# Attention stage: reassigned PSUM banks for the q and k transposes, with their waits, and reordered filler work on the Vector and Scalar engines

A Trainium2 kernel in raw Bass, reviewed for correctness before it was run.

## The reference

~~~python
import numpy as np
import jax
import jax.numpy as jnp
def _softmax(x, axis=-1):
    return jax.nn.softmax(x, axis=axis)
def _gelu(x):
    return jax.nn.gelu(x, approximate=True)
def _silu(x):
    return jax.nn.silu(x)
def _sigmoid(x):
    return jax.nn.sigmoid(x)
def _layernorm(x, axis=-1, eps=1e-05):
    m = jnp.mean(x, axis=axis, keepdims=True)
    v = jnp.var(x, axis=axis, keepdims=True)
    return (x - m) / jnp.sqrt(v + eps)
def _scatter_add(tgt, idx, src, axis=0):
    return tgt.at[idx].add(src)
def _segment_sum(src, seg, n):
    return jax.ops.segment_sum(src, seg, n)
kernel_name = 'mk_xattn_ffn_d1_seqx_r4_145707'
def setup_inputs(seed: int=0):
    np.random.seed(seed)
    _w = jnp.asarray
    def _rec_inputs():
        import jax
        import jax.numpy as jnp
        _rk = jax.random.key(seed)
        x = -7.109e-05 + 0.9999 * jax.random.normal(jax.random.fold_in(_rk, 1), (4, 512, 512), jnp.float32)
        _lenS = 512 - jax.random.randint(jax.random.fold_in(_rk, 7), (4,), 0, max(1, 512 // 4) + 1, jnp.int32)
        _lenS2 = 512 - jax.random.randint(jax.random.fold_in(_rk, 8), (4,), 0, max(1, 512 // 4) + 1, jnp.int32)
        _ctx_2048P = jax.random.normal(jax.random.fold_in(_rk, 11), (4, 16, 512), jnp.float32)
        _ctx_2048c = jax.random.dirichlet(jax.random.fold_in(_rk, 511), 0.3 * jnp.ones((16,), jnp.float32), (4, 512))
        _ctx_2048t = jnp.einsum('bsk,bkd->bsd', _ctx_2048c, _ctx_2048P)
        _ctx_2048t = _ctx_2048t * jax.lax.rsqrt(jnp.mean(jnp.square(_ctx_2048t)) + 1e-12) * 0.953939
        ctx_2048 = -3.05549e-07 + 0.0199987 * (_ctx_2048t + 0.3 * jax.random.normal(jax.random.fold_in(_rk, 611), (4, 512, 512), jnp.float32))
        return (x, ctx_2048)
    x, ctx_2048 = _rec_inputs()
    def _L0_xattn_setup():
        import jax, jax.numpy as jnp
        import numpy as np
        FP8_MAX = 448.0
        ACT_EPS = 0.0001
        W_EPS = 1e-06
        BLK = 128
        def quant_dequant_act_1x128(x):
            E, M, K = x.shape
            xb = x.reshape(E, M, K // BLK, BLK)
            amax = jnp.max(jnp.abs(xb), axis=-1, keepdims=True)
            safe = jnp.maximum(amax, ACT_EPS)
            q = (xb * (FP8_MAX / safe)).astype(jnp.float8_e4m3fn)
            return (q.astype(jnp.float32) * (safe / FP8_MAX)).reshape(E, M, K)
        def quant_dequant_weight_128x128(w):
            E, N, K = w.shape
            wb = w.reshape(E, N // BLK, BLK, K // BLK, BLK)
            amax = jnp.max(jnp.abs(wb), axis=(2, 4), keepdims=True)
            safe = jnp.maximum(amax, W_EPS)
            q = (wb * (FP8_MAX / safe)).astype(jnp.float8_e4m3fn)
            return (q.astype(jnp.float32) * (safe / FP8_MAX)).reshape(E, N, K)
        key = jax.random.key(seed)
        kx, kw = jax.random.split(key)
        E, M, K, N = (8, 1024, 512, 512)
        x = jax.random.normal(kx, (E, M, K), dtype=jnp.float32)
        weight = jax.random.normal(kw, (E, N, K), dtype=jnp.float32) * 0.02
        return {'x': x, 'weight': weight}
    _L0_xattn_all = _L0_xattn_setup()
    _L0_xattn_in = {k: v for k, v in _L0_xattn_all.items() if k in ()}
    del _L0_xattn_all
    def _L0_ffn_setup():
        import jax, jax.numpy as jnp
        import numpy as np
        ROPE_THETA = 1000000.0
        TOP_K = 2
        def rmsnorm(x, w, eps=1e-06):
            xf = x.astype(jnp.float32)
            n = jax.lax.rsqrt(jnp.mean(xf * xf, axis=-1, keepdims=True) + eps)
            return (xf * n).astype(x.dtype) * w
        def rope_tables(seq_len, head_dim):
            freqs = 1.0 / ROPE_THETA ** (jnp.arange(0, head_dim, 2, dtype=jnp.float32) / head_dim)
            t = jnp.arange(seq_len, dtype=jnp.float32)
            f = jnp.outer(t, freqs)
            return (jnp.cos(f), jnp.sin(f))
        def apply_rope(x, cos, sin):
            half = x.shape[-1] // 2
            x1, x2 = (x[..., :half], x[..., half:])
            c = cos[None, None]
            s = sin[None, None]
            return jnp.concatenate([x1 * c - x2 * s, x2 * c + x1 * s], axis=-1)
        key = jax.random.key(seed)
        ks = jax.random.split(key, 8)
        B, S, D = (2, 512, 512)
        Hq, Hkv, hd = (16, 4, 128)
        E, I = (8, 352)
        sc = 0.02
        return {'hidden': jax.random.normal(ks[0], (B, S, D), jnp.float32), 'attn_norm_w': jnp.ones((D,), jnp.float32), 'q_w': jax.random.normal(ks[1], (Hq * hd, D), jnp.float32) * sc, 'k_w': jax.random.normal(ks[2], (Hkv * hd, D), jnp.float32) * sc, 'v_w': jax.random.normal(ks[3], (Hkv * hd, D), jnp.float32) * sc, 'o_w': jax.random.normal(ks[4], (D, Hq * hd), jnp.float32) * sc, 'q_norm_w': jnp.ones((hd,), jnp.float32), 'k_norm_w': jnp.ones((hd,), jnp.float32), 'ffn_norm_w': jnp.ones((D,), jnp.float32), 'gate_w': jax.random.normal(ks[5], (E, D), jnp.float32) * sc, 'wg': jax.random.normal(ks[6], (E, I, D), jnp.float32) * sc, 'wu': jax.random.normal(ks[7], (E, I, D), jnp.float32) * sc, 'wd': jax.random.normal(jax.random.fold_in(key, 99), (E, D, I), jnp.float32) * sc}
    _L0_ffn_all = _L0_ffn_setup()
    _L0_ffn_in = {k: v for k, v in _L0_ffn_all.items() if k in ('attn_norm_w', 'q_w', 'k_w', 'v_w', 'o_w', 'q_norm_w', 'k_norm_w', 'ffn_norm_w', 'gate_w', 'wg', 'wu', 'wd')}
    del _L0_ffn_all
    return {'x': x, 'ctx_2048': ctx_2048, 'L0_ffn_attn_norm_w': _L0_ffn_in['attn_norm_w'], 'L0_ffn_q_w': _L0_ffn_in['q_w'], 'L0_ffn_k_w': _L0_ffn_in['k_w'], 'L0_ffn_v_w': _L0_ffn_in['v_w'], 'L0_ffn_o_w': _L0_ffn_in['o_w'], 'L0_ffn_q_norm_w': _L0_ffn_in['q_norm_w'], 'L0_ffn_k_norm_w': _L0_ffn_in['k_norm_w'], 'L0_ffn_ffn_norm_w': _L0_ffn_in['ffn_norm_w'], 'L0_ffn_gate_w': _L0_ffn_in['gate_w'], 'L0_ffn_wg': _L0_ffn_in['wg'], 'L0_ffn_wu': _L0_ffn_in['wu'], 'L0_ffn_wd': _L0_ffn_in['wd']}
def reference(x, ctx_2048, L0_ffn_attn_norm_w, L0_ffn_q_w, L0_ffn_k_w, L0_ffn_v_w, L0_ffn_o_w, L0_ffn_q_norm_w, L0_ffn_k_norm_w, L0_ffn_ffn_norm_w, L0_ffn_gate_w, L0_ffn_wg, L0_ffn_wu, L0_ffn_wd):
    import jax
    import jax.numpy as jnp
    def _L0_xattn_ref(x, weight):
        import jax, jax.numpy as jnp
        import numpy as np
        FP8_MAX = 448.0
        ACT_EPS = 0.0001
        W_EPS = 1e-06
        BLK = 128
        def quant_dequant_act_1x128(x):
            E, M, K = x.shape
            xb = x.reshape(E, M, K // BLK, BLK)
            amax = jnp.max(jnp.abs(xb), axis=-1, keepdims=True)
            safe = jnp.maximum(amax, ACT_EPS)
            q = (xb * (FP8_MAX / safe)).astype(jnp.float8_e4m3fn)
            return (q.astype(jnp.float32) * (safe / FP8_MAX)).reshape(E, M, K)
        def quant_dequant_weight_128x128(w):
            E, N, K = w.shape
            wb = w.reshape(E, N // BLK, BLK, K // BLK, BLK)
            amax = jnp.max(jnp.abs(wb), axis=(2, 4), keepdims=True)
            safe = jnp.maximum(amax, W_EPS)
            q = (wb * (FP8_MAX / safe)).astype(jnp.float8_e4m3fn)
            return (q.astype(jnp.float32) * (safe / FP8_MAX)).reshape(E, N, K)
        xq = quant_dequant_act_1x128(x)
        wq = quant_dequant_weight_128x128(weight)
        return jnp.einsum('emk,enk->emn', xq, wq)
    def _L0_ffn_ref(hidden, attn_norm_w, q_w, k_w, v_w, o_w, q_norm_w, k_norm_w, ffn_norm_w, gate_w, wg, wu, wd):
        import jax, jax.numpy as jnp
        import numpy as np
        ROPE_THETA = 1000000.0
        TOP_K = 2
        def rmsnorm(x, w, eps=1e-06):
            xf = x.astype(jnp.float32)
            n = jax.lax.rsqrt(jnp.mean(xf * xf, axis=-1, keepdims=True) + eps)
            return (xf * n).astype(x.dtype) * w
        def rope_tables(seq_len, head_dim):
            freqs = 1.0 / ROPE_THETA ** (jnp.arange(0, head_dim, 2, dtype=jnp.float32) / head_dim)
            t = jnp.arange(seq_len, dtype=jnp.float32)
            f = jnp.outer(t, freqs)
            return (jnp.cos(f), jnp.sin(f))
        def apply_rope(x, cos, sin):
            half = x.shape[-1] // 2
            x1, x2 = (x[..., :half], x[..., half:])
            c = cos[None, None]
            s = sin[None, None]
            return jnp.concatenate([x1 * c - x2 * s, x2 * c + x1 * s], axis=-1)
        B, S, D = hidden.shape
        hd = q_norm_w.shape[0]
        Hq = q_w.shape[0] // hd
        Hkv = k_w.shape[0] // hd
        n_rep = Hq // Hkv
        h = rmsnorm(hidden, attn_norm_w)
        q = (h @ q_w.T).reshape(B, S, Hq, hd)
        k = (h @ k_w.T).reshape(B, S, Hkv, hd)
        v = (h @ v_w.T).reshape(B, S, Hkv, hd)
        q = rmsnorm(q, q_norm_w).transpose(0, 2, 1, 3)
        k = rmsnorm(k, k_norm_w).transpose(0, 2, 1, 3)
        v = v.transpose(0, 2, 1, 3)
        cos, sin = rope_tables(S, hd)
        q = apply_rope(q, cos, sin)
        k = apply_rope(k, cos, sin)
        k = jnp.repeat(k, n_rep, axis=1)
        v = jnp.repeat(v, n_rep, axis=1)
        scale = 1.0 / jnp.sqrt(jnp.float32(hd))
        scores = jnp.einsum('bhqd,bhkd->bhqk', q, k) * scale
        causal = jnp.tril(jnp.ones((S, S), bool))
        scores = jnp.where(causal[None, None], scores, jnp.finfo(scores.dtype).min)
        attn = jnp.einsum('bhqk,bhkd->bhqd', jax.nn.softmax(scores, axis=-1), v)
        attn = attn.transpose(0, 2, 1, 3).reshape(B, S, Hq * hd)
        hidden = hidden + attn @ o_w.T
        h2 = rmsnorm(hidden, ffn_norm_w)
        T = B * S
        E = gate_w.shape[0]
        tok = h2.reshape(T, D)
        probs = jax.nn.softmax(tok @ gate_w.T, axis=-1)
        topv, topi = jax.lax.top_k(probs, TOP_K)
        topw = topv / (jnp.sum(topv, axis=-1, keepdims=True) + 1e-09)
        combine = jnp.zeros((T, E), tok.dtype).at[jnp.arange(T)[:, None], topi].set(topw)
        eg = jnp.einsum('td,eid->eti', tok, wg)
        eu = jnp.einsum('td,eid->eti', tok, wu)
        eo = jnp.einsum('eti,edi->etd', jax.nn.silu(eg) * eu, wd)
        moe_out = jnp.einsum('te,etd->td', combine, eo).reshape(B, S, D)
        return hidden + moe_out
    x = x + _L0_xattn_ref(_layernorm(x, axis=-1), ctx_2048)
    x = x + _L0_ffn_ref(_layernorm(x, axis=-1), L0_ffn_attn_norm_w, L0_ffn_q_w, L0_ffn_k_w, L0_ffn_v_w, L0_ffn_o_w, L0_ffn_q_norm_w, L0_ffn_k_norm_w, L0_ffn_ffn_norm_w, L0_ffn_gate_w, L0_ffn_wg, L0_ffn_wu, L0_ffn_wd)
    return x
_drawn_inputs = setup_inputs
def setup_inputs(seed=0):
    import zlib
    import numpy as np
    out = dict(_drawn_inputs(seed))
    spreads = {'L0_ffn_attn_norm_w': (1.0, 0.6),
     'L0_ffn_q_norm_w': (1.0, 0.6),
     'L0_ffn_k_norm_w': (1.0, 0.6),
     'L0_ffn_ffn_norm_w': (1.0, 0.6)}
    factors = {'L0_ffn_gate_w': 4.244, 'L0_ffn_wg': 3.793, 'L0_ffn_wu': 3.727, 'L0_ffn_wd': 3.713}
    for name, (base, spread) in spreads.items():
        noise = np.random.default_rng([zlib.crc32(name.encode()), seed]).standard_normal(out[name].shape)
        drawn = base * np.exp(spread * noise) if base else spread * noise
        out[name] = jnp.asarray(drawn.astype(out[name].dtype))
    for name, factor in factors.items():
        out[name] = (out[name] * factor).astype(out[name].dtype)
    return out
~~~

## The kernel before

This version passed the check below.

Parts that the change does not touch are left out, as marked.

~~~python
import concourse.bass as bass
from concourse import mybir
from contextlib import ExitStack
F32 = mybir.dt.float32
F32R = mybir.dt.float32r
BF16 = mybir.dt.bfloat16
U32 = mybir.dt.uint32
I32 = mybir.dt.int32
ALU = mybir.AluOpType
ACT = mybir.ActivationFunctionType
AX = mybir.AxisListType
B, S, D = 4, 512, 512
P = 128
NT = B * S // P
TT = S // P
KC = D // P
HD = 128
HQ, HKV = 16, 4
G = HQ // HKV
E, I = 8, 352
IC = -(-I // P)
IP = IC * P
FP8_MAX = 448.0
RSQRT_MAGIC = float(0x5F3759DF)
EXPONENT_BITS = 0x7F800000
FP8_LEAST_NORMAL = 2.0 ** -6
FP8_ROUND = 1.5 * 2.0 ** 20
SPLITS = ((0, 0), (0, 1), (1, 0))
# ... lines 29 to 49 left out
def build(nc, x, ctxT, w_attn, wqkvo, qn, kn, cos, sin, w_ffn, gateT, wexp, ident_d, mask_d, ranklow_d, out):
    ctx = ExitStack()
    with ctx:
        acc = ctx.enter_context(nc.sbuf_tensor("acc", [P, NT, D], F32))
        ident = ctx.enter_context(nc.sbuf_tensor("ident", [P, P], F32))
        identb = ctx.enter_context(nc.sbuf_tensor("identb", [P, P], BF16))
        x1_dram = nc.dram_tensor("x1_scratch", (P, NT, D), F32, kind="Internal").ap()
        hT_dram = nc.dram_tensor("hT_scratch", (B, P, 2 * KC * S), F32, kind="Internal").ap()
        quant_projection(nc, x, ctxT, w_attn, ident_d, acc, ident, identb, x1_dram, hT_dram)
        attention(nc, wqkvo, qn, kn, cos, sin, mask_d, acc, ident, identb, hT_dram)
        with ExitStack() as moe:
            tokT = [moe.enter_context(nc.sbuf_tensor(f"tokT_{n}", [P, KC, B * S], F32R)) for n in ("hi", "lo")]
            combine = moe.enter_context(nc.sbuf_tensor("combine", [P, NT, E], F32))
            router(nc, w_ffn, gateT, ranklow_d, acc, ident, tokT, combine, x1_dram)
            experts(nc, wexp, acc, tokT, combine, out)
def quant_projection(nc, x, ctxT, w_attn, ident_d, acc, ident, identb, x1_dram, hT_dram):
    with ExitStack() as ctx:
        def sb(name, shape, dt=F32):
            return ctx.enter_context(nc.sbuf_tensor(name, shape, dt))
        def sem(name):
            return ctx.enter_context(nc.semaphore(name))
# ... lines 71 to 97 left out
        part = [ctx.enter_context(nc.psum_tensor(f"part{i}", [P, S], F32)) for i in range(KC)]
        trq = [ctx.enter_context(nc.psum_tensor(f"trq{i}", [P, KC, P], BF16)) for i in range(2)]
        trh = [ctx.enter_context(nc.psum_tensor(f"trh{i}", [P, S], F32)) for i in range(2)]
# ... lines 101 to 223 left out
                own.chain(nc.vector.tensor_scalar(amax[:, :], amax[:, :], 1e-4, None, ALU.max))
                own.chain(nc.vector.reciprocal(ainv[:, :], amax[:, :]))
                nc.vector.tensor_scalar(ainv[:, :], ainv[:, :], FP8_MAX, None, ALU.mult).then_inc(xhat_ready, 1)
                cblock = cs[:, bass.ds(b * KC, KC), :].rearrange("p c (n k) -> p (c n) k", k=P)
                own.chain(nc.vector.tensor_tensor(cv[:, :].rearrange("p (a k) -> p a k", k=P), cblock,
                                                  cinv[:, bass.ds(b * 16, 16)].unsqueeze(2).broadcast_to([P, 16, P]), ALU.mult))
                own.chain(nc.vector.tensor_scalar(cm[:, :].bitcast(U32), cv[:, :].bitcast(U32), EXPONENT_BITS, None, ALU.bitwise_and))
                nc.vector.tensor_scalar(cm[:, :], cm[:, :], FP8_LEAST_NORMAL, FP8_ROUND, ALU.max, ALU.mult).then_inc(ctx_magic, 1)
                own.chain(nc.vector.tensor_scalar(ascale[:, :], amax[:, :], 1.0 / FP8_MAX, None, ALU.mult))
                for t in range(TT):
                    own.done(nc.vector.tensor_tensor(comb[:, t, :, :], cscale[:, bass.ds(b * 16, 16)].rearrange("p (k n) -> p k n", n=4),
                                                     ascale[:, t * KC:(t + 1) * KC].unsqueeze(2).broadcast_to([P, KC, 4]), ALU.mult))
                for t in range(TT):
                    dve.wait_ge(v_ready, TT * b + t + 1)
                    own.chain(nc.vector.tensor_scalar(m[:, t, :].bitcast(U32), v[:, t, :].bitcast(U32), EXPONENT_BITS, None, ALU.bitwise_and))
                    nc.vector.tensor_scalar(m[:, t, :], m[:, t, :], FP8_LEAST_NORMAL, FP8_ROUND, ALU.max, ALU.mult).then_inc(magic_ready, 1)
                for t in range(TT):
                    for k in range(KC):
                        dve.wait_ge(part_done, TT * KC * b + KC * t + k + 1)
                        if k:
                            dve.wait_ge(part_used, TT * KC * b + KC * t + k)
                        for n in range(4):
                            x1 = xs[:, bass.ds(b * TT + t, 1), n * P:(n + 1) * P].rearrange("p a d -> p (a d)")
                            last = nc.vector.scalar_tensor_tensor(x1, part[k][:, n * P:(n + 1) * P], comb[:, t, k, n:n + 1], x1,
                                                                  ALU.mult, ALU.add)
                        last.then_inc(part_used, 1)
                wait_apart(dve, passed, part_used, TT * KC * (b + 1))
                moments(lambda t: xs[:, bass.ds(b * TT + t, 1), :].rearrange("p a d -> p (a d)"))
                own.chain(nc.vector.tensor_scalar(var[:, :], mv[:, :, 1], 1e-5, None, ALU.add))
                rsqrt(nc, own.chain, rstd[:, :], var[:, :], t1[:, :], t2[:, :])
                for t in range(TT):
                    own.done(nc.vector.tensor_scalar(acc[:, bass.ds(b * TT + t, 1), :].rearrange("p a d -> p (a d)"),
                                                     xs[:, bass.ds(b * TT + t, 1), :].rearrange("p a d -> p (a d)"),
                                                     mv[:, t, 0:1], rstd[:, t:t + 1], ALU.subtract, ALU.mult))
                own.chain(nc.vector.tensor_tensor(t1[:, :], rstd[:, :], rstd[:, :], ALU.mult))
                own.chain(nc.vector.tensor_tensor(var[:, :], t1[:, :], mv[:, :, 1], ALU.mult))
                nc.vector.tensor_scalar(var[:, :], var[:, :], 1e-6, None, ALU.add).then_inc(x1_ready, 1)
                dve.wait_ge(x1_ready, b + 1)
                rsqrt(nc, own.chain, rstd[:, :], var[:, :], t1[:, :], t2[:, :])
                for t in range(TT):
                    nc.vector.tensor_scalar(hn[:, t, :], acc[:, bass.ds(b * TT + t, 1), :].rearrange("p a d -> p (a d)"),
                                            rstd[:, t:t + 1], None, ALU.mult).then_inc(hn_ready, 1)
                for t in range(TT):
                    dve.wait_ge(hi_ready, TT * b + t + 1)
                    for k in range(KC):
                        last = nc.vector.scalar_tensor_tensor(hT[1][:, k, t * P:(t + 1) * P], trh[t % 2][:, k * P:(k + 1) * P],
                                                              wcol[:, k:k + 1], hT[0][:, k, t * P:(t + 1) * P].bitcast(F32),
                                                              ALU.mult, ALU.subtract)
                    last.then_inc(lo_ready, 1)
                assert own.n == per_batch, own.n
LOOP1_STEPS = 75
FILL = {(0, 1): [("u", 4)], (0, 2): [("q", 0)], (0, 3): [("kv", 0), ("q", 1)],
        (1, 1): [("kv", 1)], (1, 2): [("q", 2)], (1, 3): [("kv", 2)],
        (2, 1): [("q", 3)], (2, 2): [("kv", 3)], (2, 3): [("n", 0), ("o", 0)],
        (3, 1): [("o", 1)], (3, 2): [("m", 0), ("o", 2)], (3, 3): [("t", 0), ("t", 1), ("t", 2), ("o", 3), ("t", 3)]}
def attention(nc, wqkvo, qn, kn, cos, sin, mask_d, acc, ident, identb, hT_dram):
    with ExitStack() as ctx:
        def sb(name, shape, dt=F32):
            return ctx.enter_context(nc.sbuf_tensor(name, shape, dt))
        def sem(name):
            return ctx.enter_context(nc.semaphore(name))
        CH = 512
        NCH, RING, QKV = 10, 5, 6
        R = G * HD + HD
        KEYS = [(q + 1) * P for q in range(TT)]
        P_AT = [sum(KEYS[:q]) for q in range(TT)]
        QS = [S - j * P for j in range(TT)]
        PT_AT = [sum(QS[:j]) for j in range(TT)]
        hT = sb("hTb", [P, 2, KC, S], F32R)
        stage = [sb(f"stage{i}", [P, CH]) for i in range(RING)]
        w = [sb(f"w_{n}", [P, NCH * CH], F32R) for n in ("hi", "lo")]
        tab = {(n, f): sb(f"tab_{n}_{f}", [P, TT, HD]) for n in "qk" for f in "cs"}
        rot = [sb(f"rot{i}", [P, R]) for i in range(2)]
        r = sb("r", [P, TT, R])
        qT = [sb(f"qT_{n}", [P, G, S], F32R) for n in ("hi", "lo")]
        kT = [[sb(f"kT{i}_{n}", [P, S], F32R) for n in ("hi", "lo")] for i in range(2)]
        v = [[sb(f"v{i}_{n}", [P, TT, HD], F32R) for n in ("hi", "lo")] for i in range(2)]
        prob = [sb(f"prob{i}", [P, sum(KEYS)]) for i in range(2)]
        pT = [sb(f"pT_{n}", [P, sum(QS)], F32R) for n in ("hi", "lo")]
        aT = [[sb(f"aT{i}_{n}", [P, G, S], F32R) for n in ("hi", "lo")] for i in range(2)]
        mask = sb("mask", [P, P], BF16)
        ssum = sb("ssum", [P, TT, G + 1])
        rn = sb("rn", [P, TT, G + 1])
        n1, n2, n15 = (sb(n, [P, TT * (G + 1)]) for n in ("n1", "n2", "n15"))
        scale = [sb(f"scale{i}", [P, TT, G]) for i in range(2)]
        nscale = [sb(f"nscale{i}", [P, TT, G]) for i in range(2)]
        top, bias = sb("top", [P, G * TT]), sb("bias", [P, G * TT])
        total, rtotal = sb("total", [P, G * TT]), sb("rtotal", [P, G * TT])
        bank = [ctx.enter_context(nc.psum_tensor(f"bank{i}", [P, S], F32)) for i in range(8)]
        SC, PT, PV = 3, 5, 7
        TR = (2, PT, PT + 1, 2, 2)
        const_in, ht_in, mask_ready = sem("const_in2"), sem("ht_in"), sem("mask_ready")
        stage_in = [sem(f"stage_in{i}") for i in range(RING)]
        w_hi, w_split = sem("w_hi"), sem("w_split")
        projq, projkv = sem("projq"), sem("projkv")
        q_squared, kv_squared = sem("q_squared"), sem("kv_squared")
        q_rotated, kv_rotated, rope_added, k_ready = sem("q_rotated"), sem("kv_rotated"), sem("rope_added"), sem("k_ready")
        qk_tr, qk_hi, qk_lo = sem("qk_tr"), sem("qk_hi"), sem("qk_lo")
        scored, biased, exp_done, inverted = sem("scored"), sem("biased"), sem("exp_done"), sem("inverted")
        prob_ready, prob3_ready, norm_seed, norm_done, pool_own = (sem(n) for n in ("prob_ready", "prob3_ready", "norm_seed", "norm_done", "pool_own"))
        pt_tr, pt_hi, pt_lo, pv_step = sem("pt_tr"), sem("pt_hi"), sem("pt_lo"), sem("pv_step")
        at_hi, at_lo, o_done, o_added = sem("at_hi"), sem("at_lo"), sem("o_done"), sem("o_added")
        dve_own = sem("dve_own")
        FREE = {exp_done: 2, pt_lo: 2, pv_step: 4, at_lo: 1, o_added: 8, o_done: 5, projkv: 1, projq: 1, q_rotated: 1,
                q_squared: 1, kv_rotated: 1, kv_squared: 1, rope_added: 2, qk_lo: 1}
        block = ctx.enter_context(nc.Block())
        def wq(i, k):
            return w[i][:, k * CH:(k + 1) * CH]
        def wkv(i, k):
            return w[i][:, G * CH + k * 2 * HD:G * CH + (k + 1) * 2 * HD]
        def wo(i, h):
            return w[i][:, (QKV + h) * CH:(QKV + h + 1) * CH]
        def batches(engine, attend):
            attend(0, 0, True, False)
            with engine.Fori(0, HKV - 1) as g:
                for b in range(1, B):
                    attend(g, b, False, False)
                attend(g + 1, 0, False, False)
            for b in range(1, B):
                attend(HKV - 1, b, False, b == B - 1)
        def fill(h, place, handlers, first, last):
            for kind, i in FILL.get((h, place), ()):
                if kind in handlers and not (first and kind == "o") and not (last and kind not in "ou"):
                    handlers[kind](i)
        @block.sync
        def _(sp):
            def load(g, c, slot):
                src = wqkvo[g, c, :, :] if isinstance(g, int) else wqkvo[bass.ds(g, 1), c, :, :].rearrange("g p n -> (g p) n")
                sp.dma_start(stage[slot][:, :], src).then_inc(stage_in[slot], 16)
            def load_group(g, chunks):
                for i in chunks:
                    sp.wait_ge(w_split, NCH * g + QKV + i - RING + 1)
                    load(g if i < NCH - QKV else g + 1, (QKV + i) % NCH, (QKV + i) % RING)
            for i, (norm, table) in enumerate(((qn, cos), (kn, sin))):
                sp.dma_start(prob[i][:, 0:HD], norm.rearrange("(a d) -> a d", a=1).broadcast_to([P, HD])).then_inc(const_in, 16)
                sp.dma_start(prob[i][:, 256:256 + TT * HD // 2], table).then_inc(const_in, 16)
            sp.dma_start(prob[0][:, 1024:1024 + P], mask_d).then_inc(const_in, 16)
            for s in range(QKV):
                if s >= RING:
                    sp.wait_ge(w_split, s - RING + 1)
                load(0, s, s % RING)
            with sp.Fori(0, HKV - 1) as g:
                load_group(g, range(NCH))
            load_group(HKV - 1, range(NCH - QKV))
            sp.wait_ge(w_split, NCH * HKV)
        @block.gpsimd
        def _(pool):
# ... lines 371 to 387 left out
                        own.chain(nc.gpsimd.tensor_tensor(y, y, n1[:, :], ALU.mult))
                nc.gpsimd.tensor_tensor(y, y, n1[:, :], ALU.mult).then_inc(norm_done, 1)
                assert own.n == NEWTON_STEPS
            def normalise(it, h, q):
                pool.wait_ge(inverted, 16 * it + 4 * h + q + 1)
                p = prob[h % 2][:, P_AT[q]:P_AT[q] + KEYS[q]]
                nc.gpsimd.tensor_tensor(p, p, rtotal[:, 4 * h + q:4 * h + q + 1].broadcast_to([P, KEYS[q]]), ALU.mult).then_inc(prob_ready, 1)
            def attend(g, b, first, last):
                it = 4 * g + b
                work = {"kv": lambda t: add_rope(it + 1, t), "n": lambda _: newton(it + 1)}
                for h in range(G):
                    normalise(it, h, 0)
                    normalise(it, h, 1)
                    fill(h, 1, work, first, last)
                    normalise(it, h, 2)
                    fill(h, 2, work, first, last)
                    fill(h, 3, work, first, last)
                if b == 0:
                    for c in range(QKV, NCH):
                        split_lo(NCH * g + c, c)
                if b == 2 and not (isinstance(g, int) and g == HKV - 1):
                    for c in range(QKV):
                        split_lo(NCH * (g + 1) + c, c)
            pool.sem_inc(rope_added, FREE[rope_added])
            for c in range(QKV):
                split_lo(c, c)
            nc.gpsimd.memset(n15[:, :], 1.5).then_inc(pool_own, 1)
            for t in range(TT):
                add_rope(0, t)
            newton(0)
            batches(pool, attend)
        @block.tensor
        def _(pe):
            def project(g, b, t, kv):
                j = 4 * g + b
                if t == 0 and not kv:
                    pe.wait_ge(ht_in, 16 * (j + 1))
                if b == 0 and t == 0:
                    pe.wait_ge(w_split, NCH * g + (QKV if kv else G))
                if kv:
                    pe.wait_ge(kv_rotated, FREE[kv_rotated] + TT * j + t)
                else:
                    pe.wait_ge(q_rotated, FREE[q_rotated] + TT * j + t)
                if t == 0:
                    pe.wait_ge(o_added, TT * j)
                o = bank[1][:, 0:2 * HD] if kv else bank[0][:, :]
                for k in range(KC):
                    for n, (a, c) in enumerate(SPLITS):
                        last = nc.tensor.matmul(o, hT[:, a, k, t * P:(t + 1) * P], wkv(c, k) if kv else wq(c, k),
                                                start=(k == 0 and n == 0), stop=(k == KC - 1 and n == 2))
                last.then_inc(projkv if kv else projq, 1)
            def transpose_qk(j, i):
                if i == 0:
                    pe.wait_ge(k_ready, j + 1)
                if i in (0, 3, 4):
                    pe.wait_ge(qk_lo, FREE[qk_lo] + (G + 1) * j + {0: 0, 3: 1, 4: 4}[i])
                at = G * HD if i == 0 else (i - 1) * HD
                for t in range(TT):
                    last = nc.tensor.transpose(bank[TR[i]][:, t * P:(t + 1) * P], r[:, t, at:at + HD], ident[:, :])
                last.then_inc(qk_tr, 1)
            def score(it, b, h, q):
                if q == 0:
                    pe.wait_ge(qk_lo, FREE[qk_lo] + (G + 1) * it + h + 2)
                pe.wait_ge(exp_done, FREE[exp_done] + 16 * it + 4 * h + q - 1)
                o = bank[SC + q % 2]
                for n, (a, c) in enumerate(SPLITS):
                    nc.tensor.matmul(o[:, 0:KEYS[q]], qT[a][:, h, q * P:(q + 1) * P], kT[b % 2][c][:, 0:KEYS[q]], start=(n == 0), stop=False)
                nc.tensor.matmul(o[:, q * P:(q + 1) * P], identb[:, :], mask[:, :], start=False, stop=True).then_inc(scored, 1)
            def transpose_p(s, h, j):
                if j == 0:
                    pe.wait_ge(prob_ready, 3 * s + 3)
                    pe.wait_ge(prob3_ready, s + 1)
                pe.wait_ge(pt_lo, FREE[pt_lo] + 4 * s + j - 1)
                for q in range(j, TT):
                    last = nc.tensor.transpose(bank[PT + j % 2][:, (q - j) * P:(q - j + 1) * P],
                                               prob[h % 2][:, P_AT[q] + j * P:P_AT[q] + (j + 1) * P], ident[:, :])
                last.then_inc(pt_tr, 1)
            def values(s, b, h, j):
                if h == 0 and j == 0:
                    pe.wait_ge(kv_rotated, FREE[kv_rotated] + s + TT)
                if j == 0:
                    pe.wait_ge(at_lo, FREE[at_lo] + s)
                pe.wait_ge(pt_lo, FREE[pt_lo] + 4 * s + j + 1)
                for n, (a, c) in enumerate(SPLITS):
                    last = nc.tensor.matmul(bank[PV][:, j * P:S], v[b % 2][a][:, j, :], pT[c][:, PT_AT[j]:PT_AT[j] + QS[j]],
                                            start=(j == 0 and n == 0), stop=(j == TT - 1 and n == 2))
                last.then_inc(pv_step, 1)
            def output(g, b, t, projected):
                o = 4 * g + b
                if t == 0:
                    pe.wait_ge(w_split, NCH * (g + 1))
                    pe.wait_ge(at_lo, FREE[at_lo] + G * (o + 1))
                if projected and t == 0:
                    pe.wait_ge(q_rotated, FREE[q_rotated] + TT * (o + 2) + 4)
                if projected and t == 1:
                    pe.wait_ge(kv_rotated, FREE[kv_rotated] + TT * (o + 2) + 4)
                pe.wait_ge(o_added, FREE[o_added] + TT * o + max(t - 1, 0))
                for h in range(G):
                    for n, (a, c) in enumerate(SPLITS):
                        last = nc.tensor.matmul(bank[t % 2][:, :], aT[b % 2][a][:, h, t * P:(t + 1) * P], wo(c, h),
                                                start=(h == 0 and n == 0), stop=(h == G - 1 and n == 2))
                last.then_inc(o_done, 1)
            def attend(g, b, first, last):
                it = 4 * g + b
                gn, bn = (g, b + 1) if b < B - 1 else (g + 1, 0)
                gp, bp = (g, b - 1) if b else (g - 1, B - 1)
                work = {"q": lambda t: project(gn, bn, t, False), "kv": lambda t: project(gn, bn, t, True),
                        "o": lambda t: output(gp, bp, t, not last), "t": lambda i: transpose_qk(it + 1, i),
                        "u": lambda i: transpose_qk(it, i)}
                for h in range(G):
                    s, hp = G * it + h - 1, (h - 1) % G
                    bv = b if h else b - 1
                    before = not (first and h == 0)
                    score(it, b, h, 0)
                    score(it, b, h, 1)
                    fill(h, 1, work, first, last)
                    if before:
                        transpose_p(s, hp, 0)
                        transpose_p(s, hp, 1)
                    score(it, b, h, 2)
                    fill(h, 2, work, first, last)
                    if before:
                        values(s, bv, hp, 0)
                        transpose_p(s, hp, 2)
                        values(s, bv, hp, 1)
                        transpose_p(s, hp, 3)
                    score(it, b, h, 3)
                    if before:
                        values(s, bv, hp, 2)
                        values(s, bv, hp, 3)
                    fill(h, 3, work, first, last)
            pe.sem_inc(projkv, FREE[projkv])
            pe.sem_inc(projq, FREE[projq])
            pe.sem_inc(o_done, FREE[o_done])
            pe.sem_inc(pv_step, FREE[pv_step])
            pe.wait_ge(mask_ready, 1)
            for t in range(TT):
                project(0, 0, t, False)
                project(0, 0, t, True)
            for i in range(G):
                transpose_qk(0, i)
            batches(pe, attend)
            s = HQ * B - 1
            for j in range(TT):
                transpose_p(s, G - 1, j)
                if j:
                    values(s, B - 1, G - 1, j - 1)
            values(s, B - 1, G - 1, TT - 1)
            for t in range(TT):
                output(HKV - 1, B - 1, t, False)
        @block.scalar
        def _(act):
            def load_hT(j, bn):
                act.dma_start(hT[:, :, :, :].rearrange("p a k n -> p (a k n)").bitcast(F32), hT_dram[bn]).then_inc(ht_in, 16)
            def split_hi(s, c, nth):
                act.wait_ge(stage_in[c % RING], 16 * nth)
                nc.scalar.activation(w[0][:, c * CH:(c + 1) * CH], stage[c % RING][:, :], ACT.Copy).then_inc(w_hi, 1)
            def square_q(j, t):
                act.wait_ge(projq, FREE[projq] + TT * j + t + 1)
                act.wait_ge(rope_added, FREE[rope_added] + TT * j + t - 1)
                for h in range(G):
                    last = nc.scalar.activation(rot[t % 2][:, h * HD:(h + 1) * HD], bank[0][:, h * HD:(h + 1) * HD], ACT.Square,
                                                accum_out=ssum[:, t, h:h + 1])
                last.then_inc(q_squared, 1)
            def square_kv(j, b, t, more):
                act.wait_ge(projkv, FREE[projkv] + TT * j + t + 1)
                nc.scalar.activation(v[b % 2][0][:, t, :], bank[1][:, HD:2 * HD], ACT.Copy)
                nc.scalar.activation(rot[t % 2][:, G * HD:R], bank[1][:, 0:HD], ACT.Square, accum_out=ssum[:, t, G:G + 1]).then_inc(kv_squared, 1)
                if t == TT - 1 and more:
                    load_hT(j + 1, (b + 1) % B)
            def exponentials(it, b, h, q):
                act.wait_ge(biased, 16 * it + 4 * h + q + 1)
                nc.scalar.activation(prob[h % 2][:, P_AT[q]:P_AT[q] + KEYS[q]], bank[SC + q % 2][:, 0:KEYS[q]], ACT.Exp,
                                     bias=bias[:, 4 * h + q:4 * h + q + 1], scale=scale[b % 2][:, q, h:h + 1],
                                     accum_out=total[:, 4 * h + q:4 * h + q + 1]).then_inc(exp_done, 1)
            def hi_p(s, j):
                act.wait_ge(pt_tr, 4 * s + j + 1)
                act.wait_ge(pv_step, FREE[pv_step] + 4 * s + j - 3)
                nc.scalar.activation(pT[0][:, PT_AT[j]:PT_AT[j] + QS[j]], bank[PT + j % 2][:, 0:QS[j]], ACT.Copy).then_inc(pt_hi, 1)
            def hi_attn(s, b, h):
                act.wait_ge(pv_step, FREE[pv_step] + 4 * s + 4)
                if h == 0:
                    act.wait_ge(o_done, FREE[o_done] + s - TT)
                nc.scalar.activation(aT[b % 2][0][:, h, :], bank[PV][:, :], ACT.Copy).then_inc(at_hi, 1)
            def hi_qk(j, bn, i):
                act.wait_ge(qk_tr, (G + 1) * j + i + 1)
                o = kT[bn % 2][0][:, :] if i == 0 else qT[0][:, i - 1, :]
                nc.scalar.activation(o, bank[TR[i]][:, :], ACT.Copy).then_inc(qk_hi, 1)
            def attend(g, b, first, last):
                it, bn = 4 * g + b, (b + 1) % B
                final = isinstance(g, int) and g == HKV - 1
                work = {"q": lambda t: square_q(it + 1, t), "kv": lambda t: square_kv(it + 1, bn, t, not (final and b == 2)),
                        "t": lambda i: hi_qk(it + 1, bn, i), "u": lambda i: hi_qk(it, b, i)}
                for h in range(G):
                    s, hp = G * it + h - 1, (h - 1) % G
                    before = not (first and h == 0)
                    exponentials(it, b, h, 0)
                    exponentials(it, b, h, 1)
                    if before:
                        hi_p(s, 0)
                        hi_p(s, 1)
                    exponentials(it, b, h, 2)
                    fill(h, 1, work, first, last)
                    if before:
                        hi_p(s, 2)
                        hi_p(s, 3)
                    fill(h, 2, work, first, last)
                    exponentials(it, b, h, 3)
                    if before:
                        hi_attn(s, b if h else b - 1, hp)
                    fill(h, 3, work, first, last)
                if b == 0:
                    act.wait_ge(o_done, FREE[o_done] + 4 * TT * g)
                    for c in range(QKV, NCH):
                        split_hi(NCH * g + c, c, 2 * g + c // RING + 1)
                if b == 2 and not final:
                    act.wait_ge(projkv, FREE[projkv] + 4 * TT * (g + 1))
                    for c in range(QKV):
                        split_hi(NCH * (g + 1) + c, c, 2 * (g + 1) + c // RING + 1)
            for s in (exp_done, q_squared, kv_squared):
                act.sem_inc(s, FREE[s])
            load_hT(0, 0)
            for c in range(QKV):
                split_hi(c, c, c // RING + 1)
            for t in range(TT):
                square_q(0, t)
                square_kv(0, 0, t, True)
            for i in range(G):
                hi_qk(0, 0, i)
            batches(act, attend)
            for j in range(TT):
                hi_p(HQ * B - 1, j)
            hi_attn(HQ * B - 1, B - 1, G - 1)
        @block.vector
        def _(dve):
            def rotate(j, t, kv):
                n, at, heads, name = (bank[1][:, 0:HD], G * HD, 1, "k") if kv else (bank[0][:, :], 0, G, "q")
                src = n.rearrange("p (h d) -> p h d", h=heads)
                if kv:
                    dve.wait_ge(kv_squared, FREE[kv_squared] + TT * j + t + 1)
                else:
                    dve.wait_ge(q_squared, FREE[q_squared] + TT * j + t + 1)
                    dve.wait_ge(rope_added, FREE[rope_added] + TT * j + t - 1)
                o = r[:, t, at:at + heads * HD].rearrange("p (h d) -> p h d", h=heads)
                o2 = rot[t % 2][:, at:at + heads * HD].rearrange("p (h d) -> p h d", h=heads)
                H = HD // 2
                c, s = tab[name, "c"][:, t, :], tab[name, "s"][:, t, :]
                nc.vector.tensor_tensor(o, src, c.unsqueeze(1).broadcast_to([P, heads, HD]), ALU.mult)
                nc.vector.tensor_tensor(o2[:, :, 0:H], src[:, :, H:HD], s[:, 0:H].unsqueeze(1).broadcast_to([P, heads, H]), ALU.mult)
                last = nc.vector.tensor_tensor(o2[:, :, H:HD], src[:, :, 0:H], s[:, H:HD].unsqueeze(1).broadcast_to([P, heads, H]), ALU.mult)
                if not kv:
                    last.then_inc(q_rotated, 1)
            def rest_kv(j, b, t):
                rotate(j, t, True)
                nc.vector.tensor_tensor(v[b % 2][1][:, t, :], bank[1][:, HD:2 * HD], v[b % 2][0][:, t, :].bitcast(F32),
                                        ALU.subtract).then_inc(kv_rotated, 1)
            def start_norms(j, own):
# ... lines 645 to 669 left out
            def lo_p(s, j):
                dve.wait_ge(pt_hi, 4 * s + j + 1)
                sl = slice(PT_AT[j], PT_AT[j] + QS[j])
                nc.vector.tensor_tensor(pT[1][:, sl], bank[PT + j % 2][:, 0:QS[j]], pT[0][:, sl].bitcast(F32), ALU.subtract).then_inc(pt_lo, 1)
            def lo_attn(s, b, h):
                dve.wait_ge(at_hi, s + 1)
                nc.vector.tensor_tensor(aT[b % 2][1][:, h, :], bank[PV][:, :], aT[b % 2][0][:, h, :].bitcast(F32), ALU.subtract).then_inc(at_lo, 1)
            def lo_qk(j, bn, i):
                dve.wait_ge(qk_hi, (G + 1) * j + i + 1)
                hi, lo = (kT[bn % 2][0][:, :], kT[bn % 2][1][:, :]) if i == 0 else (qT[0][:, i - 1, :], qT[1][:, i - 1, :])
                nc.vector.tensor_tensor(lo, bank[TR[i]][:, :], hi.bitcast(F32), ALU.subtract).then_inc(qk_lo, 1)
            def add_output(o, b, t):
                dve.wait_ge(o_done, FREE[o_done] + TT * o + t + 1)
                a = acc[:, b * TT + t, :]
                nc.vector.tensor_tensor(a, bank[t % 2][:, :], a, ALU.add).then_inc(o_added, 1)
            def attend(g, b, first, last):
                it, bn = 4 * g + b, (b + 1) % B
                own = Steps(dve, dve_own, pre.n + NORM_STEPS + (NORM_STEPS + 4 * G) * it)
                work = {"q": lambda t: rotate(it + 1, t, False), "kv": lambda t: rest_kv(it + 1, bn, t),
                        "o": lambda t: add_output(it - 1, (b - 1) % B, t), "t": lambda i: lo_qk(it + 1, bn, i),
                        "u": lambda i: lo_qk(it, b, i), "n": lambda _: start_norms(it + 1, own), "m": lambda _: apply_norms(it + 1, bn, own)}
                for h in range(G):
                    s, hp = G * it + h - 1, (h - 1) % G
                    before = not (first and h == 0)
                    maxima(it, b, h, 0, own)
                    maxima(it, b, h, 1, own)
# ... lines 696 to 700 left out
                    maxima(it, b, h, 2, own)
                    fill(h, 1, work, first, last)
                    invert(it, h, 2)
                    if before:
                        lo_p(s, 2)
                        lo_p(s, 3)
                    maxima(it, b, h, 3, own)
                    fill(h, 2, work, first, last)
                    invert(it, h, 3)
                    if before:
                        lo_attn(s, b if h else b - 1, hp)
                    fill(h, 3, work, first, last)
                assert own.n == 4 * G + (0 if last else NORM_STEPS), own.n
            for s in (pt_lo, at_lo, o_added, q_rotated, kv_rotated, qk_lo):
                dve.sem_inc(s, FREE[s])
            pre = Steps(dve, dve_own)
            H = HD // 2
# ... lines 718 to 746 left out
NORM_STEPS = 4
NEWTON_STEPS = 11
def router(nc, w_ffn, gateT, ranklow_d, acc, ident, tokT, combine, x1_dram):
    with ExitStack() as ctx:
        def sb(name, shape, dt=F32):
            return ctx.enter_context(nc.sbuf_tensor(name, shape, dt))
        def sem(name):
            return ctx.enter_context(nc.semaphore(name))
# ... lines 755 to 768 left out
        tr = [ctx.enter_context(nc.psum_tensor(f"tr{i}", [P, S], F32)) for i in range(2)]
        pl = ctx.enter_context(nc.psum_tensor("pl", [P, S], F32))
        plt = ctx.enter_context(nc.psum_tensor("plt", [P, TT, P], F32))
# ... lines 772 to 877 left out
ROUTER_STEPS = 12
CW = 768
NCW = 6
def experts(nc, wexp, acc, tokT, combine, out):
    with ExitStack() as ctx:
        def sb(name, shape, dt=F32):
            return ctx.enter_context(nc.sbuf_tensor(name, shape, dt))
        def sem(name):
            return ctx.enter_context(nc.semaphore(name))
# ... lines 887 to 890 left out
        bank = [ctx.enter_context(nc.psum_tensor(f"ebank{i}", [P, S], F32)) for i in range(8)]
        DOWN = 4
# ... lines 893 to 896 left out
        FREE = {w_split: 2, gate_done: 2, h_lo: 2, down_done: 17, added: 4}
        STEPS = 2 * B
# ... lines 899 to 999 left out
def kernel(x, ctx_2048, L0_ffn_attn_norm_w, L0_ffn_q_w, L0_ffn_k_w, L0_ffn_v_w, L0_ffn_o_w, L0_ffn_q_norm_w, L0_ffn_k_norm_w,
# ... lines 1001 to 1038 left out
    args = [nc.dram_tensor(n, a.shape, mybir.dt.from_np(a.dtype), kind="ExternalInput").ap() for n, a in arrays.items()]
    out = nc.dram_tensor("out", (B * S, D), F32, kind="ExternalOutput").ap()
# ... lines 1041 to 1044 left out
~~~

## The change

The change makes the handover between attention iterations shorter. The k transpose and the first q transpose for the next iteration go to the two probability-transpose banks, which are already drained at that point, and bank 2 takes q heads 1 and 3. The tensor engine's waits follow the new bank reuse, and one added wait protects those banks before probabilities are transposed into them again. The key normalisation also moves one filler place earlier, and the Scalar engine does its first filler work before the third exponential, which matches the order on the Vector engine.

~~~diff
--- before.py
+++ after.py
@@ -274,9 +274,9 @@
 LOOP1_STEPS = 75
 FILL = {(0, 1): [("u", 4)], (0, 2): [("q", 0)], (0, 3): [("kv", 0), ("q", 1)],
         (1, 1): [("kv", 1)], (1, 2): [("q", 2)], (1, 3): [("kv", 2)],
         (2, 1): [("q", 3)], (2, 2): [("kv", 3)], (2, 3): [("n", 0), ("o", 0)],
-        (3, 1): [("o", 1)], (3, 2): [("m", 0), ("o", 2)], (3, 3): [("t", 0), ("t", 1), ("t", 2), ("o", 3), ("t", 3)]}
+        (3, 1): [("m", 0), ("o", 1)], (3, 2): [("o", 2)], (3, 3): [("t", 0), ("t", 1), ("t", 2), ("o", 3), ("t", 3)]}
 def attention(nc, wqkvo, qn, kn, cos, sin, mask_d, acc, ident, identb, hT_dram):
     with ExitStack() as ctx:
         def sb(name, shape, dt=F32):
             return ctx.enter_context(nc.sbuf_tensor(name, shape, dt))
@@ -310,9 +310,9 @@
         top, bias = sb("top", [P, G * TT]), sb("bias", [P, G * TT])
         total, rtotal = sb("total", [P, G * TT]), sb("rtotal", [P, G * TT])
         bank = [ctx.enter_context(nc.psum_tensor(f"bank{i}", [P, S], F32)) for i in range(8)]
         SC, PT, PV = 3, 5, 7
-        TR = (2, PT, PT + 1, 2, 2)
+        TR = (PT, PT + 1, 2, PT, 2)
         const_in, ht_in, mask_ready = sem("const_in2"), sem("ht_in"), sem("mask_ready")
         stage_in = [sem(f"stage_in{i}") for i in range(RING)]
         w_hi, w_split = sem("w_hi"), sem("w_split")
         projq, projkv = sem("projq"), sem("projkv")
@@ -438,10 +438,10 @@
                 last.then_inc(projkv if kv else projq, 1)
             def transpose_qk(j, i):
                 if i == 0:
                     pe.wait_ge(k_ready, j + 1)
-                if i in (0, 3, 4):
-                    pe.wait_ge(qk_lo, FREE[qk_lo] + (G + 1) * j + {0: 0, 3: 1, 4: 4}[i])
+                if i >= 2:
+                    pe.wait_ge(qk_lo, FREE[qk_lo] + (G + 1) * j + {2: 0, 3: 1, 4: 3}[i])
                 at = G * HD if i == 0 else (i - 1) * HD
                 for t in range(TT):
                     last = nc.tensor.transpose(bank[TR[i]][:, t * P:(t + 1) * P], r[:, t, at:at + HD], ident[:, :])
                 last.then_inc(qk_tr, 1)
@@ -500,8 +500,10 @@
                     before = not (first and h == 0)
                     score(it, b, h, 0)
                     score(it, b, h, 1)
                     fill(h, 1, work, first, last)
+                    if h == int(first):
+                        pe.wait_ge(qk_lo, FREE[qk_lo] + (G + 1) * it + G)
                     if before:
                         transpose_p(s, hp, 0)
                         transpose_p(s, hp, 1)
                     score(it, b, h, 2)
@@ -585,10 +587,10 @@
                     exponentials(it, b, h, 1)
                     if before:
                         hi_p(s, 0)
                         hi_p(s, 1)
+                    fill(h, 1, work, first, last)
                     exponentials(it, b, h, 2)
-                    fill(h, 1, work, first, last)
                     if before:
                         hi_p(s, 2)
                         hi_p(s, 3)
                     fill(h, 2, work, first, last)
~~~

## The check

The check is the build for the chip, then a run in the instruction-level simulator with its race detector on. The run must end, and the outputs must be finite and agree with the reference within bounds. The ways it can end:

A. it passes
B. a data race: two accesses to the same memory (SBUF, PSUM or DRAM) that nothing orders, a PSUM bank conflict among them
C. a semaphore race: a wait that different increments can meet, or an increment or clear that is not ordered with a wait and can change what the wait sees
D. deadlock or hang: instructions wait on each other for ever, whether the build finds the cycle, the simulator stops, or the run times out
E. NaN or inf turns up in an output or on the way
F. wrong values: finite, but they differ from the reference by more than the check allows
G. a read of memory that was never written or still holds another tile's data, or an access out of bounds
H. the build refuses the kernel: no space, an operand or instruction that the hardware rules do not allow, or a check of the builder such as low-precision accumulation
I. the chip stops the program with an error

## The review, before the run

**Riskiest: PSUM banks 5, 6 and 2 under `TR = (PT, PT + 1, 2, PT, 2)`.** Transposes i=0..4 now land in banks 5, 6, 2, 5, 2. ACT reads each bank in `hi_qk`. DVE reads it after `qk_hi` in `lo_qk` and then increments `qk_lo`. With the one free increment, `qk_lo` is 1+5j+n once n pieces of iteration j are drained. DVE is its only writer, in order 0 to 4.

- i=0 and i=1 have no `qk_lo` wait. In place (3,3) PE has already passed `values(s, bv, hp, 3)`, which waits `pt_lo >= 2+4s+4`. All four `lo_p` of that head are then done, and each followed `pt_hi`, so banks 5 and 6 are drained. At startup no earlier transpose has used them.
- i=2 (bank 2) waits 1+5j. Piece 4 of the previous iteration, the last user of bank 2, is drained.
- i=3 (bank 5) waits 1+5j+1, so piece 0 is drained.
- i=4 (bank 2) waits 1+5j+3, so pieces 0, 1 and 2 are drained. Piece 2 is the one that matters.
- The next `transpose_p` writes banks 5 and 6. The new wait `FREE[qk_lo] + (G + 1) * it + G` is 1+5it+4, so pieces 0 to 3 are drained, including piece 3 in bank 5. The old wait for piece 4 gave this as a side effect. The new one gives only +3, so the added line is needed.
- For `first`, h=0 runs no `transpose_p`. `h == int(first)` puts the wait at h=1, before the first one. Elsewhere it falls at h=0. In the last iteration "t" is skipped, but this iteration's pieces were made earlier.

**Deadlock on PE.** The added wait needs `lo_qk(it, 3)`, which DVE reaches in (3,3) of the previous iteration or in the prologue. It needs nothing PE issues later. In (3,3) PE runs t0, t1, t2, o3, t3. DVE follows that order, and ACT runs t0 to t3. The t3 wait needs only piece 0.

**ACT reorder.** `fill(h, 1)` now precedes exponential 2 but still follows `hi_p(s, 0)` and `hi_p(s, 1)`. When `before` holds, those already wait for PE transposes issued after PE's own `fill(h, 1)`.
- h=0: `hi_qk(it, 4)` needs only the transpose PE issues before score 2.
- h=1: `square_kv(.., 1)` needs a projection gated by `kv_rotated` from t=0.
- h=2: `square_q(.., 3)` needs `rope_added >= 2+4j+2`, that is `add_rope` 0 and 1. Pool reaches the second in (1,1).
- None of these needs exponential 2 of the same head. The q/kv order on ACT is unchanged, so `rot`, `ssum` and `v` reuse keeps its ordering.

**`("m", 0)` moved to (3,1).** `apply_norms` depends on Pool's `newton(it + 1)` in (2,3), seeded by DVE's `start_norms` in (2,3). Before it Pool needs `normalise(it, 2, 2)` and `add_rope(it + 1, 3)`. Both are fed by DVE work from h=2, so no cycle forms.
- `scale` and `nscale` alternate by `b % 2`. The half being written was last read in it-1, that of `scale` by the exponentials.
- The k columns of `r` were last transposed an iteration earlier.
- DVE steps skipped by moving earlier (`add_output` 1, `invert` 2, `lo_p` 2 and 3, `maxima` 3) give no ordering that these buffers need.
- `own.n` totals are unchanged.

**Other checks.**
- qT reuse: `qk_tr` fires after the earlier scores in PE order, so overwriting heads 0 to 2 in (3,3) and head 3 in (0,1) is safe. `kT` alternates.
- Scores wait 1+5it+h+2, which covers k and the head's q. This holds for every h.
- Shapes, dtypes and arithmetic are unchanged. The transposes still write a full fp32 [P, S] bank.
- The added wait's expression has the value that `score` already uses at h=2, so the builder meets nothing new.

**Least trusted:** the body of `apply_norms`, which is not shown. If it relied on an ordering that arose only between places (3,1) and (3,2), the move would expose a race. Nothing visible in that gap supplies one for `r`, `rn` or `scale`.

Chances: A 91%, B 4%, C 1%, D 2%, E 0.3%, F 1%, G 0.2%, H 0.4%, I 0.1%.

Forecast: A

## The result

The version passed the check.

## Which parts matter

Each of these was run through the same check:

- the change without its part at lines 278 to 278 (from `(3, 1): [("o", 1)], (3, 2): [("m", 0), ("o", 2)], (3, 3): [("t", 0), (`) of the kernel before: passed the check
- the change without its part at lines 442 to 443 (from `if i in (0, 3, 4):`) of the kernel before: passed the check
- the change without its part at lines 504 to 504 (from `if before:`) of the kernel before: failed with a data race ("PsumBankConflict: PSUM bank conflict (core 0): PE WRITE(bank5) and the earlier Activation READ(bank5) both use PSUM bank 5, partitions 0-31, and nothing orders them: the earlier instruction is Activation instruction #244 and engine PE is only synchronized with Activation instructions through #243. Two engines may not access one 2048-byte PSUM bank within the same 32-partition quadrant at the same time, reads included and whether or not their bytes overlap (here partitions 0-127 on Activation and 0-127 on PE): the bank is one single-ported RAM per partiti")

## Why

The change turns on which wait shows that a transposed piece has left its bank. Under `TR = (PT, PT + 1, 2, PT, 2)` the five pieces sit in banks 5, 6, 2, 5 and 2. For each piece ACT reads the bank in `hi_qk`, then DVE reads it in `lo_qk` and increments `qk_lo`. With one free increment, `qk_lo` reaches 1+5j+n only when n pieces of iteration j are drained.

**Bank 5, piece 3, before the next probability transposes.** This is the tight place. PE writes piece 3 in place (3,3) of one iteration. At h=0 of the next iteration it writes bank 5 again in `transpose_p(s, hp, 0)`. The waits PE meets in between do not cover piece 3:
- `score` at h=0 waits 1+5·it+2, which is pieces 0 and 1.
- Its `exp_done` waits reach at most 2+16·it. These are exponentials that ACT issues before the `hi_qk` calls of (3,3).
- `("u", 4)` waits 1+5·it+3, which is pieces 0 to 2.
- `prob_ready` and `prob3_ready` concern the previous iteration's probabilities, and the `pt_lo` wait of that `transpose_p`, 2+4s-1, concerns `lo_p` calls of earlier heads, which DVE issues before (3,3).

The added `pe.wait_ge(qk_lo, FREE[qk_lo] + (G + 1) * it + G)` asks for 1+5·it+4, so piece 3 is drained. The run without this line failed on bank 5, PE write against Activation read, with PE synchronised only through the Activation instruction just before the one that reads. That fits piece 2 proved and piece 3 not, since ACT copies the pieces of (3,3) one after another. The message does not name the trip or the piece.

**Banks 5 and 6 for pieces 0 and 1.** They have no `qk_lo` wait. Before (3,3) PE has passed `values(s, bv, hp, 3)`, whose `pt_lo` wait is 2+4s+4. All four `lo_p` of that head have then run, each after its `hi_p`, so both banks are free.

**Bank 2.** Piece 2 waits 1+5j, so piece 4 of the previous iteration is drained. Piece 4 waits 1+5j+3, so piece 2 is drained. Piece 3 in bank 5 waits 1+5j+1, so piece 0 is drained.

**The rewritten waits are a loosening.** With the old condition and the new banks the check passed. The old i=0 wait comes earlier in PE order and covers piece 2. The old +4 for piece 4 asks for more than +3. By the same numbers, that +4 at `("u", 4)` already covered piece 3 before `transpose_p`. The added line is therefore the price of lowering +4 to +3. The old waits without the added line were not run. The old `TR` with the new waits would leave piece 4 in bank 2 with piece 3 unproved there (not run).

**The moved fillers.** With `("m", 0)` left at (3,2) the check passed, so both places are good here. The ACT reorder was not run alone. It keeps `fill(h, 1)` after `hi_p(s, 1)`, and no filler there needs exponential 2 of the same head.

**Not settled.** The evidence does not show whether the `int(first)` form is needed. In the first iteration the transposes at h=1 follow exponentials that ACT issues after the prologue's copies, which already seems to order them (not run). The body of `apply_norms` is not visible, so its safety at (3,1) rests on the pass.

## On a chip

The Trainium skill's page "PSUM — Partial Sum Buffer" says the hardware neither arbitrates nor stalls when two engines meet in one bank and quadrant, so safety on a chip rests on the same semaphore order that the race detector accepted. Whether the new order is faster on a chip is shown by nothing here.

## The review in hindsight

The forecast was right. The deciding step was listing what each value of `qk_lo` proves and comparing it with the next writer of each bank: "The old wait for piece 4 gave this as a side effect. The new one gives only +3, so the added line is needed." The run without that line failed on bank 5 between PE and Activation, as that sentence implies.

The passes with the old waits and with the old filler place agree with the rest. The review accepted the `h == int(first)` placement as safe, which it is. It did not ask whether the first iteration needs the wait at all, a question of economy that does not affect the verdict. Its doubt about `apply_norms` concerned code that is left out and was given a low chance.

## What to carry to other kernels

When a wait is lowered or moved, list every buffer it protected, including those guarded only because a later instruction on the same engine came after it. Here, with piece 3 moved to bank 5, one count lower on the transposes' wait no longer covers the next user of that bank, and the separate wait before that user closes the gap. When PSUM banks are reassigned, take each bank's next writer and compute which semaphore value proves that every reader of the previous contents is done. As the Trainium skill's PSUM page has it, guard by bank and quadrant, reads included.
